# A change to a kernel

A Trainium2 kernel in raw Bass. Each change is traced through the code before it is run; then its result is given, and at the end why.

## The inputs

From the reference program:

~~~python
kernel_name = 'mk_flamingo_gated_d2_seqx_r8_b286d2'
~~~

The reference program's inputs, by name, type and shape:

~~~text
x: float32 [4, 256, 128]
ctx_512: float32 [4, 512, 64]
g_xattn: float32 [2]
g_ffn: float32 [2]
L0_xattn_Wk: float32 [128, 128]
L0_xattn_bk: float32 [128]
L0_xattn_Wq: float32 [128, 128]
L0_xattn_bq: float32 [128]
L0_xattn_Wv: float32 [128, 128]
L0_xattn_bv: float32 [128]
L0_xattn_Wck: float32 [64, 128]
L0_xattn_bck: float32 [128]
L0_xattn_Wcq: float32 [128, 128]
L0_xattn_bcq: float32 [128]
L0_xattn_Wcv: float32 [64, 128]
L0_xattn_bcv: float32 [128]
L0_xattn_Wp: float32 [128, 128]
L0_xattn_bp: float32 [128]
L0_ffn_gate_w: float32 [8, 128]
L0_ffn_wi_gate: float32 [8, 512, 128]
L0_ffn_wi_up: float32 [8, 512, 128]
L0_ffn_wo: float32 [8, 128, 512]
L1_xattn_Wq: float32 [128, 128]
L1_xattn_bq: float32 [128]
L1_xattn_Wk: float32 [64, 128]
L1_xattn_bk: float32 [128]
L1_xattn_Wv: float32 [64, 128]
L1_xattn_bv: float32 [128]
L1_ffn_Wg: float32 [8, 128]
L1_ffn_bg: float32 [8]
L1_ffn_w1: float32 [8, 256, 128]
L1_ffn_w2: float32 [8, 128, 128]
~~~

## The kernel

This version passes the check below. Parts that the changes do not touch are left out, as marked.

~~~python
from contextlib import ExitStack
import concourse.bass as bass
from concourse import mybir
F32 = mybir.dt.float32
BF16 = mybir.dt.bfloat16
U32 = mybir.dt.uint32
ALU = mybir.AluOpType
ACT = mybir.ActivationFunctionType
AX = mybir.AxisListType
P = 128
BANK = 512
EPS = 1e-5
CAPACITY_FACTOR = 1.25
NEG = -1.0e30
Q_PART = (0, 0, 0, 1, 1, 2)
K_PART = (0, 1, 2, 0, 1, 0)
B_Q, B_CQ, B_K = range(3)
def flamingo_gated_kernel(nc, a, out):
    B, S, D = a["x"].shape
    SC, DC = a["ctx_512"].shape[1:]
    H = 16
    HD = D // H
    SCALE = float(HD) ** -0.5
    NT = B * S // P
    QT = S // P
    NC = B * SC // P
    CT = SC // P
    TOK = B * S
    E = a["L0_ffn_gate_w"].shape[0]
    NF0 = a["L0_ffn_wi_gate"].shape[1] // P
    NF1 = a["L1_ffn_w1"].shape[1] // 2 // P
    CAPACITY = max(int(TOK / E * CAPACITY_FACTOR), 1)
    assert D == P and QT == 2 and CT == 4 and NF1 == 1 and NF0 == 4 and E == 8 and HD == 8
    PAIR, PAR = H // 2, 2
    NPROD = len(Q_PART)
    GROUP = 64 // HD
    M_ROW = NPROD
    QW = 2 * S
    KW = S + SC
    XW = QW + KW
    HA = HD + 1
    QUAD = 4
    ZW = 4 * (D + 1)
    NPT = 2 * 3 * QUAD
    P_BATCHES = 3
    S2_BANK, S2_RING = 4, 3
    ctx = ExitStack()
    with ctx:
        def sb(name, shape, dt=F32):
            return ctx.enter_context(nc.sbuf_tensor(name, shape, dt))
        def sem(name):
            return ctx.enter_context(nc.semaphore(name))
        x_sb = sb("x_sb", [P, NT, D])
        w_q = sb("w_q", [P, D])
        w_k = sb("w_k", [P, D])
        w_cq = sb("w_cq", [P, D])
        w_v = sb("w_v", [P, D])
        w_p = sb("w_p", [P, D])
        w_ck = sb("w_ck", [DC + 1, D])
        w_cv = sb("w_cv", [DC + 1, D])
        w1_q = sb("w1_q", [P, D])
        w1_k = sb("w1_k", [DC + 1, D])
        w1_v = sb("w1_v", [DC + 1, D])
        w_perm = sb("w_perm", [P, 4, D])
        b_perm = sb("b_perm", [3, D])
        b_rows = sb("b_rows", [3, D])
        b1_row = sb("b1_row", [1, D])
# ... lines 68 to 74 stand in the diff
        gates = sb("gates", [P, 4])
        tanh_g = sb("tanh_g", [P, 4])
# ... lines 77 to 84 stand in the diff
        half_neg = sb("half_neg", [P, NT])
        table = sb("table", [P, 1])
        bp_g = sb("bp_g", [P, D])
        ln_stats = sb("ln_stats", [P, NT, 6])
        ln_mv = sb("ln_mv", [P, NT, 2])
        ln_rstd = sb("ln_rstd", [P, NT])
        h_rows = sb("h_rows", [P, NT, D + 1])
        h_sb = h_rows[:, :, 0:D]
        h_t = sb("h_t", [P, TOK])
        c_t = sb("c_t", [DC + 1, NC * P])
        qk = sb("qk", [P, 2, XW])
        qk_r = sb("qk_r", [P, 2, XW])
        parts = sb("parts", [P, B, 3, XW], BF16)
        qcat = sb("qcat", [P, B, PAIR, QW], BF16)
        kcat = sb("kcat", [P, B, PAIR, KW], BF16)
        zeros = sb("zeros", [P, ZW])
        v_aug = sb("v_aug", [P, NT + NC, H, HA])
        N_P_PARTS = P_BATCHES * 3 * XW // (2 * BANK)
        N_P_MORE = NPT - 2 * (2 * XW // BANK) - N_P_PARTS
        p_more = sb("p_more", [P, N_P_MORE * BANK])
        p_slots = [x.rearrange("p (s n) -> p s n", n=BANK)[:, i, :]
                   for x, m in ((qk[:, :, :].rearrange("p s n -> p (s n)"), 2 * XW // BANK),
                                (qk_r[:, :, :].rearrange("p s n -> p (s n)"), 2 * XW // BANK),
                                (p_more[:, :], N_P_MORE),
                                (parts[:, 0:P_BATCHES].rearrange("p b c n -> p (b c n)")[:, 0:N_P_PARTS * 2 * BANK]
                                 .bitcast(F32), N_P_PARTS)) for i in range(m)]
        ot_sb = sb("ot_sb", [P, BANK])
        nmax = sb("nmax", [P, 2, QT, PAR, PAIR // 2, 2])
        nmax_r = sb("nmax_r", [P, QT * PAR, PAIR])
        nmax_p = sb("nmax_p", [P, 2, QT * PAR, 3, PAIR], BF16)
        nmax_t = sb("nmax_t", [2 * PAR * 3 * PAIR // 2, 2, S], BF16)
        o_sb = sb("o_sb", [P, 2, 2 * QT, QUAD, HA])
        o_rec = sb("o_rec", [P, 2, 2 * QT, QUAD])
        o_n = sb("o_n", [P, 2, 2 * QT, QUAD, HD])
        y_sb, y_t = h_sb, h_t
        x1_sb = sb("x1_sb", [P, NT, D])
        c_sb = x1_sb[:, :, :].rearrange("p t (u d) -> p (t u) d", d=DC)
        lg = sb("lg", [P, NT, E])
        top = sb("top", [P, NT, 8])
        top_i = sb("top_i", [P, NT, 8], U32)
        top_f = sb("top_f", [P, 2, NT])
        gap = sb("gap", [P, NT])
        e_gap = sb("e_gap", [P, NT])
        w_top = sb("w_top", [P, 2, NT])
        pick = sb("pick", [P, 2, NT, E])
        pick_b = sb("pick_b", [P, 2, NT, E], BF16)
        comb = sb("comb", [P, NT, E])
        def q_place(first, n):
            return qcat[:, :].rearrange("p a b n -> p (a b n)").bitcast(F32)[:, first:first + n]
        def k_place(slot, first, n):
            return kcat[:, slot].rearrange("p b n -> p (b n)").bitcast(F32)[:, first:first + n]
        EW = 3 * NF0 * P
        N_SPARE = 2
        assert KW * PAIR // 2 == 2 * EW
        SLOTS = 2 * CAPACITY
        NST = 3
        ST_ROWS = (P, P, SLOTS - 2 * P)
        assert 0 < ST_ROWS[2] <= P and SLOTS % 64 == 0
        HALF = D // 2
        assert ST_ROWS[2] == HALF
        ZROWS = E * SLOTS
        rows_in = nc.dram_tensor("rows_in", [ZROWS, D + 1], F32, kind="Internal").ap()
        rows_back = nc.dram_tensor("rows_back", [2 * TOK, D], F32, kind="Internal").ap()
        slot_base = sb("slot_base", [P, 2, NT])
        cnt = sb("cnt", [P, 2, NT])
        chosen = sb("chosen", [P, 2, NT, E])
        valid = sb("valid", [P, 2, NT])
        slot = sb("slot", [P, 2, NT])
        put_f = sb("put_f", [P, 2, NT])
        put_at = sb("put_at", [P, 2, NT], U32)
        rank_off = sb("rank_off", [P, NST])
        back_f = sb("back_f", [P, E, 3])
        back_at = sb("back_at", [P, E, 3], U32)
        spare = parts[:, :, :, :].rearrange("p b c n -> p (b c n)").bitcast(F32)
        xs = spare[:, 0:E * 3 * (D + 1)].rearrange("p (e t d) -> p e t d", e=E, t=3)
        raw1_f = spare[:, E * 3 * (D + 1):E * 3 * (D + 1) + N_SPARE * EW]
        def raw_f(e):
            return k_place(e // 2, e % 2 * EW, EW) if e < E - N_SPARE else raw1_f[:, (e - E + N_SPARE) * EW:(e - E + N_SPARE + 1) * EW]
        def w_t_f(e):
            return k_place(3, e * EW, EW) if e < 2 else raw_f(e - 2)
        raw = [raw_f(e).rearrange("p (m n d) -> p m n d", m=3, n=NF0) for e in range(E)]
        w_t = [w_t_f(e).rearrange("p (m f) -> p m f", m=3) for e in range(E)]
        hh = q_place(0, 2 * NF0 * SLOTS).rearrange("p (s f k) -> p s f k", s=2, f=NF0)
        hh1 = q_place(0, 2 * BANK).rearrange("p (s k) -> p s k", s=2)
        xs_t = p_more[:, 0:2 * SLOTS].rearrange("p (s k) -> p s k", s=2)
# ... lines 170 to 175 stand in the diff
        v1 = q_place(AFTER_HH + 6 * D + NC * P, NC * D).rearrange("p (t d) -> p t d", t=NC)
        q1_t = qk[:, :, SC:SC + BANK]
        raw1 = raw1_f.rearrange("p (e m d) -> p e m d", e=E, m=3)
        w1_t = k_place(0, 0, E * 3 * P).rearrange("p (e m f) -> p e m f", e=E, m=3)
        p1 = qk[:, :, 0:SC]
        p1_t = qk_r[:, :, 0:SC]
        s1_nmax = sb("s1_nmax", [P, NT])
        s1_sum = sb("s1_sum", [P, NT])
        s1_rec = sb("s1_rec", [P, NT])
        psum = ctx.enter_context(nc.psum_tensor("psum", [P, 8 * BANK], F32))
        def bank(i, n=1):
            return psum[:, i * BANK:(i + n) * BANK]
        in_x = [sem(f"in_x{i}") for i in range(2)]
        in_ctx = [sem(f"in_ctx{i}") for i in range(2)]
        in_wck = sem("in_wck")
        in_wq = sem("in_wq")
        in_w = sem("in_w")
        wide_in = sem("wide_in")
        in_late = sem("in_late")
        consts = sem("consts")
        zero_in = sem("zero_in")
        pad_in = [sem(f"pad_in{n}") for n in range(B)]
        perm_in = sem("perm_in")
        tanh_in = sem("tanh_in")
        stats_in = [sem(f"stats_in{i}") for i in range(4)]
        rstd_in = [sem(f"rstd_in{i}") for i in range(4)]
        h_in = [sem(f"h_in{i}") for i in range(4)]
        job_done = sem("job_done")
        job_act = sem("job_act")
        high_act = sem("high_act")
        rest_in = sem("rest_in")
        mid_in = sem("mid_in")
        parts_in = sem("parts_in")
        early_in = sem("early_in")
        self_in = sem("self_in")
        cat_in = [sem(f"cat_in{n}") for n in range(B)]
        s1_full = sem("s1_full")
        s1_free = sem("s1_free")
        split_in = sem("split_in")
        mrow_in = [sem(f"mrow_in{n}") for n in range(2 * B)]
        s2_full = sem("s2_full")
        p_in = sem("p_in")
        masked = sem("masked")
        pv_done = sem("pv_done")
        ot_in = sem("ot_in")
        o_full = sem("o_full")
        o_clear = sem("o_clear")
        y_tail = sem("y_tail")
        rec_in = sem("rec_in")
        y_in = sem("y_in")
        xb_in = sem("xb_in")
        yt_full = sem("yt_full")
        yt_in = sem("yt_in")
        gw_in = sem("gw_in")
        proj_full = sem("proj_full")
        x1_in = sem("x1_in")
        x3_in = sem("x3_in")
        x4_in = sem("x4_in")
        ht_full = [sem(f"ht_full{i}") for i in range(4)]
        ht_act = [sem(f"ht_act{i}") for i in range(4)]
        ht_dve = [sem(f"ht_dve{i}") for i in range(4)]
        lg_full = [sem(f"lg_full{i}") for i in range(2)]
        gap_in = [sem(f"gap_in{i}") for i in range(2)]
        e_gap_in = [sem(f"e_gap_in{i}") for i in range(2)]
        pick_in = sem("pick_in")
        zeroed = sem("zeroed")
        put_in = sem("put_in")
        back_in = sem("back_in")
        put_out = sem("put_out")
        xs_in = [sem(f"xs_in{e}") for e in range(E)]
        xt_full = sem("xt_full")
        xt_in = sem("xt_in")
        eo_out = [sem(f"eo_out{i}") for i in range(2)]
        got_in = [sem(f"got_in{s}") for s in range(2)]
        count_full = sem("count_full")
        raw_in = [sem(f"raw_in{e}") for e in range(E)]
        raw1_in = sem("raw1_in")
        tr_full = [sem(f"tr_full{i}") for i in range(2)]
        wt_in = [sem(f"wt_in{i}") for i in range(2)]
        gu_full = [sem(f"gu_full{i}") for i in range(2)]
# ... lines 256 to 275 left out
            def link(ins):
                count[0] += 1
                ins.then_inc(s, 1)
                eng.wait_ge(s, count[0])
# ... lines 280 to 307 left out
        for n in range(NPART):
            u = units_of(n)
            if n:
                u.insert(TURN_LAG, ("turn", n - 1))
            pass1 += u
        pass1.append(("turn", NPART - 1))
        turn_at = {u[1]: i for i, u in enumerate(pass1) if u[0] == "turn"}
        split_after = {b: max(i for i, u in enumerate(pass1) if u[0] != "turn" and u[1] == b)
# ... lines 316 to 324 left out
        NHT = TOK // BANK
        TPH = BANK // P
        EARLY = 3 * QT
        EARLY_AT = dict(rows=81, project=83, turn=89, router=91, count=94)
# ... lines 329 to 381 left out
        for step in range(STEPS * (NG + 1)):
            if step < STEPS * NG:
                for par in range(PAR):
                    s2_place[2 * step + par] = len(s2_place) + len(ot_place)
# ... lines 386 to 392 left out
        def _(sp):
# ... lines 394 to 439 left out
                    for m, w in enumerate(expert_weights(e)):
                        sp.dma_start(raw[e][:, m, :, :], w).then_inc(raw_in[e], 16)
            lay_out_batch(1)
            pad(1)
            pad(2)
            zero_rows = [(rows_in, ZW), (rows_back, 4 * D)]
            for n in range(NPART):
                sp.wait_ge(s1_free, turn_at[n] + 1)
                for par in range(PAR):
                    r = 3 * PP * 2 * par
                    first = 64 * par + M_ROW
                    dst = qcat[first:first + 2 * GROUP + 1:GROUP, n // 2]
                    if n % 2 == 0 and par == 0:
                        sp.wait_ge(pad_in[n // 2], 16 * 4)
                    sp.dma_start(dst[:, PP * (n % 2):PP * (n % 2 + 1), :],
                                 nmax_t[r:r + 3 * PP * 2, n % 2, :]).then_inc(mrow_in[n], 16)
                if n == 0:
                    lay_out_batch(2)
                if n == 1:
                    load_late()
                    pad(3)
                    lay_out_batch(3)
                if n in (2, 3):
                    for rows, w in zero_rows[n - 2:n - 1]:
                        n_each = rows.shape[0] * rows.shape[1] // P // w
                        sp.dma_start(rows.rearrange("r d -> (r d)").rearrange("(p m w) -> p m w", p=P, w=w),
                                     zeros[:, 0:w].unsqueeze(1).to_broadcast([P, n_each, w])).then_inc(zeroed, 16)
                if n >= 4 and n % 2 == 0:
                    load_experts(n // 2 - 2)
            load_experts(2)
            sp.wait_ge(pv_done, NG)
            load_experts(3)
            sp.wait_ge(put_out, 16 * 2 * NT)
            for e in range(E):
                first = e * SLOTS
                sp.dma_start(xs[:, e, 0:2, :], rows_in[first:first + 2 * P, :].rearrange("(p t) d -> p t d", t=2))\
                    .then_inc(xs_in[e], 16)
                sp.dma_start(xs[0:ST_ROWS[2], e, 2, :], rows_in[first + 2 * P:first + SLOTS, :]).then_inc(xs_in[e], 16)
            w1 = a["L1_ffn_w1"].rearrange("e (m p) d -> m p e d", m=2)
            raw1_of = [w1[0], w1[1], a["L1_ffn_w2"].rearrange("e d f -> d e f")]
            sp.wait_ge(tr_full[0], 3 * E)
            for m in range(3):
                sp.dma_start(raw1[:, :, m, :], raw1_of[m]).then_inc(raw1_in, 16)
            for i in range(2):
                sp.wait_ge(eo_out[i], 16 * 3 * (E // 2))
            back = rows_back.rearrange("(k t p) d -> k p t d", k=2, p=P)
            for s in range(NHT):
                half = slice(s * TPH, (s + 1) * TPH)
                for k in range(2):
                    sp.dma_start(got[:, k, half, :], back[k, :, half, :]).then_inc(got_in[s], 16)
            out_v = out.rearrange("b (t p) d -> p (b t) d", p=P)
            for s in range(NHT):
                sp.wait_ge(x4_in, s + 1)
                sp.dma_start(out_v[:, s * TPH:(s + 1) * TPH, :], x_sb[:, s * TPH:(s + 1) * TPH, :]).then_inc(stored, 16)
            sp.wait_ge(stored, 16 * NHT)
        @block.gpsimd
        def _(pool):
            link = linker(pool, pool_step)
            made = [0]
            def const(ins):
                made[0] += 1
                ins.then_inc(consts, 1)
                pool.wait_ge(consts, made[0])
            link(pool.memset(ident[:, :], 0.0))
            const(pool.affine_select(out=ident[:, :], in_=ident[:, :], pattern=[[-1, P]], compare_op=ALU.not_equal,
                                     fill=1.0, base=0, channel_multiplier=1))
            const(pool.memset(half_neg[:, :], -0.5))
            const(pool.memset(c_t[DC:DC + 1, 0:SC], 1.0))
            pool.memset(ones_b[:, :], 1.0).then_inc(zero_in, 1)
            def rstd_group(i, first, end):
                tiles = slice(first, end)
                pool.wait_ge(stats_in[i], end)
                link(pool.tensor_scalar(ln_rstd[:, tiles], ln_mv[:, tiles, 1], EPS, None, ALU.add))
                pool.tensor_tensor(ln_rstd[:, tiles], ln_rstd[:, tiles], half_neg[:, tiles],
                                   ALU.pow).then_inc(rstd_in[i], 1)
            def rstd(i):
                for first, end in groups_of(i):
                    rstd_group(i, first, end)
            rstd_group(0, *groups_of(0)[0])
            pool.wait_ge(rstd_in[0], 1)
# ... lines 520 to 529 stand in the diff
            const(pool.iota(iota_e[:, :], pattern=[[1, E]], base=0, channel_multiplier=0,
                            allow_small_or_imprecise_dtypes=True))
            const(pool.iota(h_rows[:, :, D], pattern=[[P, NT]], base=1, channel_multiplier=1,
                            allow_small_or_imprecise_dtypes=True))
            link(pool.iota(rank_off[:, 0:2], pattern=[[1, 2]], base=0, channel_multiplier=2,
                           allow_small_or_imprecise_dtypes=True))
            const(pool.iota(rank_off[:, 2:3], pattern=[[1, 1]], base=2 * P, channel_multiplier=1,
                            allow_small_or_imprecise_dtypes=True))
            link(pool.tensor_scalar(rank_off[:, :], rank_off[:, :], CAPACITY - 0.5, float(TOK), ALU.is_ge, ALU.mult))
            const(pool.tensor_scalar(rank_off[:, :], rank_off[:, :], -1.0, None, ALU.add))
            for k in range(2):
                const(pool.memset(slot_base[:, k, :], float(k * CAPACITY - 1)))
            const(pool.memset(v_aug[:, :, :, HD:HA], 1.0))
            for b in range(SPLIT_DVE, B):
                pool.wait_ge(high_act, b - SPLIT_DVE + 1)
                pool.wait_ge(rest_in, b)
                pool.wait_ge(parts_in, SPLIT_DVE)
                pool.tensor_tensor(qk_r[:, b % 2, :], qk[:, b % 2, :], parts[:, b, 0, :],
                                   ALU.subtract).then_inc(rest_in, 1)
                pool.wait_ge(mid_in, b - SPLIT_DVE + 1)
                pool.tensor_tensor(parts[:, b, 2, :], qk_r[:, b % 2, :], parts[:, b, 1, :],
                                   ALU.subtract).then_inc(parts_in, 1)
            def normalise(n):
                pool.wait_ge(rec_in, n + 1)
                link(pool.tensor_tensor(o_n[:, n % 2].rearrange("p k h d -> p (k h) d"),
                                        o_sb[:, n % 2].rearrange("p k h d -> p (k h) d")[:, :, 0:HD],
                                        o_rec[:, n % 2].rearrange("p k h -> p (k h)").unsqueeze(2)
                                        .to_broadcast([P, 2 * QT * QUAD, HD]), ALU.mult))
                b, at = n // (H // QUAD), n % (H // QUAD) * QUAD * HD
                pool.tensor_tensor(y_sb[:, QT * b:QT * (b + 1), at:at + QUAD * HD],
                                   o_n[:, n % 2, 0:QT].rearrange("p t h d -> p t (h d)"),
                                   o_n[:, n % 2, QT:2 * QT].rearrange("p t h d -> p t (h d)"),
                                   ALU.add).then_inc(y_in, 1)
            def add_bias():
                pool.wait_ge(in_late, 16 * N_IN_LATE)
                pool.wait_ge(tanh_in, 1)
                link(pool.tensor_tensor(b_p[:, :], b_p[:, :], bp_v[:, :], ALU.add))
                link(pool.tensor_scalar(bp_g[:, :], b_p[:, :], tanh_g[:, 0:1], None, ALU.mult))
                pool.tensor_tensor(x1_sb[:, :, :], x_sb[:, :, :], bp_g[:, :].unsqueeze(1).to_broadcast([P, NT, D]),
                                   ALU.add).then_inc(xb_in, 1)
            def split_max(n):
                pool.wait_ge(s1_free, split_after[n] + 1)
                whole = nmax[:, n % 2].rearrange("p t r q k -> p (t r) (q k)")
                part = [nmax_p[:, n % 2, :, i, :] for i in range(3)]
                link(pool.tensor_copy(part[0], whole))
                link(pool.tensor_tensor(nmax_r[:, :, :], whole, part[0], ALU.subtract))
                link(pool.tensor_copy(part[1], nmax_r[:, :, :]))
                pool.tensor_tensor(part[2], nmax_r[:, :, :], part[1], ALU.subtract).then_inc(split_in, 1)
            split_before = {}
            for n in range(SPLIT_POOL, NPART):
                head = next(x for x in range(0, NHEAD, 2) if pass1_before(3 * x // 2) > split_after[n])
                split_before.setdefault(head, []).append(n)
            for head in range(NHEAD):
                for n in split_before.get(head, ()):
                    split_max(n)
                if head == 5 * QUAD:
                    add_bias()
                pool.wait_ge(p_in, s2_place[unit_of(head, 0)] + 1)
                diag = p_slots[unit_of(head, 0) % NPT].rearrange("p (c q) -> p c q", q=P)[:, 0:3:2, :]
                pool.affine_select(out=diag, in_=diag, pattern=[[0, 2], [1, P]], compare_op=ALU.is_ge, fill=0.0,
                                   base=0, channel_multiplier=-1).then_inc(masked, 1)
                if head % QUAD == QUAD - 1 and 3 * QUAD <= head < (TAIL + 3) * QUAD:
                    normalise(head // QUAD - 3)
                if head == RSTD_AFTER:
                    rstd_group(1, *groups_of(1)[0])
            def put(t, k):
                pool.indirect_dma_start(out=rows_in[0:E * SLOTS, :],
                                        out_offset=bass.IndirectOffsetOnAxis(ap=put_at[:, k, t:t + 1], axis=0),
                                        in_=h_rows[:, t, :], in_offset=None, bounds_check=E * SLOTS - 1,
                                        oob_is_err=False).then_inc(put_out, 16)
            pool.wait_ge(zeroed, 16 * N_ZERO)
            pool.wait_ge(put_in, 1)
            for i in range(2 * EARLY):
                if i == RSTD_PUT:
                    rstd_group(1, *groups_of(1)[1])
                put(i // 2, i % 2)
            pool.wait_ge(put_in, 2)
            for t in range(EARLY, NT):
                for k in range(2):
                    put(t, k)
# ... lines 610 to 621 left out
        def _(act):
# ... lines 623 to 636 left out
            for j, (kind, i) in enumerate(jobs):
# ... lines 638 to 650 left out
                if (kind, i) == ("v", 2):
                    act.wait_ge(in_w, 16 * N_IN_W)
                    act.wait_ge(zero_in, 2)
                    act.activation(bv_wide[:, :], zeros[:, 0:D], ACT.Identity, bias=bv_col[:, :]).then_inc(wide_in, 1)
# ... lines 655 to 658 left out
                if kind == "ct":
                    act.activation(c_t[0:DC, i * BANK:(i + 1) * BANK], src[0:DC, :], ACT.Copy).then_inc(job_act, 1)
# ... lines 661 to 695 left out
            for i in range(N_P_PARTS):
                for n in range(i * 2 * BANK // (3 * XW), ((i + 1) * 2 * BANK - 1) // (3 * XW) + 1):
# ... lines 698 to 705 left out
            for u in range(3 * NHEAD):
                head, w = 2 * (u // 6) + u % 2, (S + P if u % 6 < 2 else BANK)
# ... lines 708 to 719 left out
            def take_ht(i):
                act.wait_ge(ht_full[i], 1)
                act.activation(h_t[:, 0:BANK], bank(0), ACT.Copy).then_inc(ht_act[i], 1)
# ... lines 723 to 767 left out
            for j in range(2 * B):
                act.wait_ge(kv1_full, j + 1)
                src = bank(KV1_BANK[j])
                if j < B:
                    act.activation(k1_t[:, j * BANK:(j + 1) * BANK], src, ACT.Copy).then_inc(kv1_act, 1)
# ... lines 773 to 793 left out
        def _(dve):
            link = linker(dve, dve_step)
            def permute(dst, src):
                dve.tensor_copy(dst.rearrange("k (par d pair) -> k par d pair", pair=PAIR, par=PAR),
                                src[:, :].rearrange("k (pair par d) -> k par d pair", pair=PAIR, par=PAR))\
# ... lines 799 to 824 left out
            def split(b, first, end, last):
                cols = slice(first, end)
# ... lines 827 to 866 left out
            for i, u in enumerate(pass1):
                dve.wait_ge(s1_full, i + 1)
                src = bank(2 * (i % 2), 2)
                if u[0] == "turn":
                    if u[1] >= 2:
                        dve.wait_ge(mrow_in[u[1] - 2], 16 * PAR)
                    dve.tensor_copy(nmax_t[:, u[1] % 2, :],
                                    src[0:2 * PAR * 3 * PP, 0:S // 2].bitcast(BF16)).then_inc(s1_free, 1)
                else:
# ... lines 876 to 879 left out
                    dve.tensor_reduce(dst[:, :, n * g:n * (g + 1)],
                                      src.rearrange("p (r q k) -> p r q k", r=PAR, q=n),
# ... lines 882 to 909 left out
            def add_projected(number, place, at, first, end):
                rows = x1_sb[:, first:end, :].rearrange("p t d -> p (t d)")
                dve.wait_ge(proj_full, number)
                dve.scalar_tensor_tensor(out=rows, in0=bank(place)[:, at:at + (end - first) * P], scalar=tanh_g[:, 0:1], in1=rows,
                                         op0=ALU.mult, op1=ALU.add).then_inc(x1_in, 1)
            def take_ht(i):
                dve.wait_ge(ht_full[i], 2)
                dve.tensor_copy(h_t[:, BANK:TOK], bank(1)).then_inc(ht_dve[i], 1)
            def choose(layer, group=0, first=0, end=NT):
                tiles, n = slice(first, end), end - first
# ... lines 920 to 972 left out
            def ways_back():
                for e in range(E):
                    dve.wait_ge(xs_in[e], 16 * 2)
                for rows, tiles in ((slice(0, P), slice(0, 2)), (slice(0, ST_ROWS[2]), slice(2, NST))):
                    number = xs[rows, :, tiles, D]
                    f, n = back_f[rows, :, tiles], tiles.stop - tiles.start
                    link(dve.tensor_scalar(f, number, 0.0, FAR, ALU.is_equal, ALU.mult))
                    link(dve.tensor_tensor(f, f, number, ALU.add))
                    link(dve.tensor_tensor(f, f, rank_off[rows, tiles].unsqueeze(1)
                                           .to_broadcast([rows.stop, E, n]), ALU.add))
                    dve.tensor_copy(back_at[rows, :, tiles], f).then_inc(back_in, 1)
            def routed_experts():
# ... lines 985 to 1000 left out
                for s in range(NHT):
                    dve.wait_ge(got_in[s], 16 * 2)
                    for t in halves(s):
                        ins = dve.scalar_tensor_tensor(out=x_sb[:, t, :], in0=got[:, 0, t, :],
# ... lines 1005 to 1007 left out
                    for t in halves(s):
                        ins = dve.scalar_tensor_tensor(out=x_sb[:, t, :], in0=got[:, 1, t, :],
# ... lines 1010 to 1013 left out
            def dense_experts():
                def take_down(n):
# ... lines 1016 to 1028 left out
                    if e == E - 1:
                        dve.wait_ge(dn_taken[1], n + 1)
                        half = slice(s * TPH, (s + 1) * TPH)
# ... lines 1032 to 1109 left out
                link(dve.reciprocal(s1_rec[:, t:t + 1], s1_sum[:, t:t + 1]))
                link(dve.tensor_tensor(s1_rec[:, t:t + 1], s1_rec[:, t:t + 1], tanh_g[:, 1:2], ALU.mult))
                if t >= 1:
                    add_values(t - 1)
                if t == NT - 2:
                    normalise(3, 0, x1_sb)
            add_values(NT - 1)
            dense_experts()
        @block.tensor
        def _(pe):
            pe.wait_ge(consts, 1)
            def project(j):
                kind, i = jobs[j]
                before = [n for n in range(j) if job_bank[n] == job_bank[j]]
                if before:
                    wait_taken(pe, before[-1])
                dst = bank(job_bank[j])
                if kind == "xt":
                    for t in range(QT * i, QT * i + QT):
                        pe.wait_ge(h_in[0], t + 1)
                        ins = pe.transpose(dst[:, (t % QT) * P:(t % QT + 1) * P], h_sb[:, t, :], ident[:, :])
                elif kind == "ct":
                    pe.wait_ge(in_ctx[min(i, 1)], 16)
                    for t in range(4 * i, 4 * i + 4):
                        ins = pe.transpose(dst[0:DC, (t % 4) * P:(t % 4 + 1) * P], c_sb[:, t, :], ident[:, :])
                elif kind == "bias":
                    pe.wait_ge(perm_in, 5)
                    ins = pe.transpose(dst[:, 0:3], b_perm[:, :], ident[0:3, 0:3])
                elif kind == "q":
                    wait_taken(pe, job_at("xt", i))
                    for c in range(2):
                        ins = pe.matmul(dst[:, c * S:(c + 1) * S], w_perm[:, c, :],
                                        h_t[:, i * S:(i + 1) * S], start=True, stop=True)
                elif kind == "k":
                    ins = pe.matmul(dst[:, 0:S], w_perm[:, 2, :],
                                    h_t[:, i * S:(i + 1) * S], start=True, stop=True)
                elif kind == "ck":
                    wait_taken(pe, job_at("ct", i))
                    pe.wait_ge(consts, 3 if i == 0 else 4)
                    if i == 0:
                        pe.wait_ge(perm_in, 1)
                    ins = pe.matmul(dst, w_perm[0:DC + 1, 3, :],
                                    c_t[:, i * SC:(i + 1) * SC], start=True, stop=True)
                elif kind == "v":
                    if i == 0:
                        pe.wait_ge(in_w, 16 * N_IN_W)
                    for t in range(QT):
                        tok = (QT * i + t) * P
                        ins = pe.matmul(dst[:, t * P:(t + 1) * P], h_t[:, tok:tok + P], w_v[:, :],
                                        start=True, stop=True)
                elif kind == "bv":
                    pe.wait_ge(wide_in, 1)
                    ins = pe.matmul(dst[:, 0:D], bv_wide[:, :], w_p[:, :], start=True, stop=True)
                else:
                    for t in range(CT):
                        tok = (CT * i + t) * P
                        ins = pe.matmul(dst[:, t * P:(t + 1) * P], c_t[:, tok:tok + P], w_cv[:, :],
                                        start=True, stop=True)
                ins.then_inc(job_done, 1)
            for j in range(N_FIRST):
                project(j)
            def pass1_unit(i):
                u = pass1[i]
                if i >= 2:
                    pe.wait_ge(s1_free, i - 1)
                first = 2 * (i % 2)
                if u[0] == "turn":
                    pe.wait_ge(split_in, u[1] + 1)
                    for t in range(QT):
                        dst = bank(first)[0:2 * PAR * 3 * PP, t * P // 2:(t + 1) * P // 2].bitcast(BF16)
                        src = nmax_p[:, u[1] % 2, PAR * t:PAR * t + PAR].rearrange("p r c q -> p (r c q)")
                        ins = pe.transpose(dst, src, ident_b[:, :])
                    ins.then_inc(s1_full, 1)
                    return
                kind, part, t, g = u
                b = part // 2
                if kind == "cross" and t == 0 and g == 0:
                    pe.wait_ge(cat_in[b], 16 * 2 * NPROD)
                    pe.wait_ge(pad_in[b], 16 * 4)
                if kind == "late" and part == 0:
# ... lines 1190 to 1200 stand in the diff
                        q, k = qcat[half, b, heads * g + n], kcat[half, b, heads * g + n]
                        dst = bank(first + par)
                        if kind == "cross":
                            ins = pe.matmul(dst, q[:, S + t * P:S + (t + 1) * P], k[:, S:KW], start=True, stop=True)
                        elif kind == "late":
                            ins = pe.matmul(dst[:, n * S:(n + 1) * S], q[:, P:S], k[:, 0:S], start=False, stop=True,
                                            skip_group_check=True)
                        else:
                            ins = pe.matmul(dst[:, n * P:(n + 1) * P], q[:, 0:P], k[:, 0:P], start=False, stop=True,
                                            skip_group_check=True)
                ins.then_inc(s1_full, 1)
            def scores2(step):
                pair, part = step // 3, step % 3
                b, g = pair // PAIR, pair % PAIR
                place = s2_place[2 * step + 1]
                if place >= S2_RING:
                    pe.wait_ge(p_in, place - S2_RING + 1)
                if g % PP == 0 and part == 0:
                    pe.wait_ge(mrow_in[pair // PP], 16 * PAR)
                for c in range(2):
                    for par in range(PAR):
                        half = slice(64 * par, 64 * par + 64)
                        dst, q, k = s2_bank(s2_place[2 * step + par]), qcat[half, b, g], kcat[half, b, g]
                        if part > 0:
                            key = S + (2 * (part - 1) + c) * P
                            ins = pe.matmul(dst[:, c * S:(c + 1) * S], k[:, key:key + P], q[:, S:QW],
                                            start=True, stop=True)
                        elif c == 0:
                            ins = pe.matmul(dst[:, 0:S], k[:, 0:P], q[:, 0:S], start=True, stop=True)
                        else:
                            ins = pe.matmul(dst[:, S:S + P], k[:, P:S], q[:, P:S], start=True, stop=True)
                        if c == 1:
                            ins.then_inc(s2_full, 1)
            def values(n, r, heads=range(QUAD)):
                part = 0 if r < 2 else 1 + (r - 2) // 2
                if r == 0:
                    if n <= TAIL:
                        pe.wait_ge(ot_in, n)
                    else:
                        pe.wait_ge(ot_in, n - 1)
                    pe.wait_ge(o_clear, 1 + int(n > TAIL))
                    pe.wait_ge(masked, QUAD * n + heads[-1] + 1)
                if n == NG - 1:
                    pe.wait_ge(p_in, s2_place[unit_of(QUAD * n + heads[-1], part)] + 1)
                elif r == 2:
                    pe.wait_ge(p_in, s2_place[3 * QUAD * (n + 1) - 1] + 1)
                for j in heads:
                    head = QUAD * n + j
                    b, h = head // H, head % H
                    p = p_slots[unit_of(head, part) % NPT]
                    if r < 2:
                        p = p[:, (0 if r == 0 else S):(S if r == 0 else S + P)]
                        cols, v = slice(r * P, S), QT * b + r
                    else:
                        c = r - 2
                        p = p[:, (c % 2) * S:(c % 2 + 1) * S]
                        cols, v = slice(S, 2 * S), NT + CT * b + c
                    ins = pe.matmul(bank(o_bank(n))[32 * j:32 * j + HA, cols], v_aug[:, v, h, :], p,
                                    start=r in (0, 2), stop=r in (1, ROUNDS - 1), skip_group_check=True)
                if r == ROUNDS - 1 and heads[-1] == QUAD - 1:
                    ins.then_inc(pv_done, 1)
            def turn_values(n):
                pe.wait_ge(ot_in, n + 1)
                if n < TAIL:
                    if ot_place[n] >= S2_RING:
                        pe.wait_ge(p_in, ot_place[n] - S2_RING + 1)
                    dst = s2_bank(ot_place[n])
                else:
                    pe.wait_ge(s1_free, len(pass1))
                    if n > TAIL:
                        pe.wait_ge(y_tail, n - TAIL)
                    dst = bank(TURN_BANK)
                for k in range(2 * QT):
                    ins = pe.transpose(dst[:, k * P:(k + 1) * P], ot_sb[:, k * P:(k + 1) * P], ident[:, :])
                ins.then_inc(o_full, 1)
            ROUNDS = 2 + CT
            wait_taken(pe, max(j for j in range(N_FIRST) if job_bank[j] < 4))
            done = 0
            while done < pass1_before(0):
                if done == 2:
# ... lines 1281 to 1312 left out
            def count_rows(group, first, end):
# ... lines 1314 to 1316 left out
                pe.matmul(dst, upto_b[:, :], pick_b[:, :, first:end, :], start=True, stop=False, skip_group_check=True)
                for d in range(1, end):
                    skip = max(d - first, 0)
                    ins = pe.matmul(dst[:, :, skip:n, :], ones_b[:, 0:P], pick_b[:, :, first + skip - d:end - d, :],
                                    start=False, stop=(d == end - 1), skip_group_check=True)
                ins.then_inc(count_full, 1)
            def route_early(step):
                if step == EARLY_AT["rows"]:
# ... lines 1325 to 1336 left out
                elif step == EARLY_AT["turn"]:
# ... lines 1338 to 1394 left out
            def routed_experts():
# ... lines 1396 to 1403 left out
                def go_down(e):
# ... lines 1405 to 1412 left out
                    for f in range(NF0):
                        for side in range(2):
                            first = f * P + side * HALF
                            ins = pe.matmul(bank(6)[side * HALF:(side + 1) * HALF, 2 * D:2 * D + HALF],
                                            hh[:, e % 2, f, 2 * P:SLOTS], w_t[e][:, 2, first:first + HALF],
                                            start=(f == 0), stop=(f == NF0 - 1), skip_group_check=True)
# ... lines 1419 to 1439 left out
            def dense_experts():
# ... lines 1441 to 1450 left out
                for i, (s, e) in enumerate(UNITS1):
# ... lines 1452 to 1457 left out
                    for m in range(2):
                        ins = pe.matmul(bank(2 + 2 * (i % 2) + m), w1_t[:, e, m, :],
                                        h_t[:, s * BANK:(s + 1) * BANK], start=True, stop=True)
# ... lines 1461 to 1502 left out
            for s in range(NHT):
                pe.wait_ge([ht_act, ht_dve][s][2], 1)
                pe.matmul(bank(4 + s), w1_q[:, :], h_t[:, s * BANK:(s + 1) * BANK],
# ... lines 1506 to 1558 left out
~~~

## The check

Each version is built for the chip and then run in the instruction-level simulator with its race detector on. The run must end, and the outputs must be finite and agree with the reference within bounds. A version can fail by a data race, a semaphore race, a deadlock, NaN or inf, wrong values, a read of memory that it has not written, or a refusal by the build. The simulator fills memory that was never written with NaN and refuses most reads of bytes that still belong to an earlier tile. The race detector takes semaphore waits and drains, with what follows from them, as order. Queue order serves between TensorE's matmuls and transposes, except in the row-tile case below; on another engine it does not order a compute instruction's write after an earlier compute instruction's read, whatever the distance. It also counts as data races, when nothing orders them, two engines on one PSUM bank and 32-partition quadrant, reads included; two matmuls from different row tiles of one tiling mode into one bank and quadrant; and two Pool instructions in which different Q7 cores both read or both write the same 16 partitions, the cores being counted from each operand's start partition. A wait on an engine's compute instruction covers its earlier compute instructions. Most reads of SBUF or PSUM bytes last written under another tensor's name are refused, padding included.

## Change 1, to the kernel above

~~~diff
--- before.py
+++ after.py
@@ -68,7 +68,6 @@
         b_col = sb("b_col", [P, 3])
         b1_col = sb("b1_col", [P, 1])
         bv_col = sb("bv_col", [P, 1])
-        bv_wide = sb("bv_wide", [P, D])
         bp_v = sb("bp_v", [P, D])
         b_p = sb("b_p", [P, D])
         b_g = sb("b_g", [P, E])
@@ -77,8 +76,9 @@
         gw_rows = sb("gw_rows", [E, 2, D])
         gw_t = sb("gw_t", [P, 2, E])
         ident = sb("ident", [P, P])
-        ident_b = sb("ident_b", [P, P], BF16)
-        mask_b = sb("mask_b", [P, P], BF16)
+        ident_w = sb("ident_w", [P, 2 * P], BF16)
+        mask_w = sb("mask_w", [P, 2 * P], BF16)
+        ident_b = ident_w[:, P // 2:P // 2 + P]
         upto_b = sb("upto_b", [P, P], BF16)
         ones_b = sb("ones_b", [P, KW], BF16)
         iota_e = sb("iota_e", [P, E])
@@ -170,6 +170,7 @@
         AFTER_HH = 2 * NF0 * SLOTS
         eo = q_place(AFTER_HH, 2 * 3 * D).rearrange("p (s t d) -> p s t d", s=2, t=3)
         got = sb("got", [P, 2, NT, D])
+        bv_wide = got[:, 0, 0, :]
         k1_t = q_place(AFTER_HH + 6 * D, NC * P)
         sg = qk_r[:, :, SC:SC + BANK]
         acc = k_place(3, 0, NT * D).rearrange("p (t d) -> p t d", t=NT)
@@ -520,10 +521,11 @@
             const(pool.memset(c_t[DC:DC + 1, SC:NC * P], 1.0))
             for first, end in groups_of(0)[1:]:
                 rstd_group(0, first, end)
+            link(pool.memset(ident_w[:, :], 0.0))
             const(pool.tensor_copy(ident_b[:, :], ident[:, :]))
-            link(pool.memset(mask_b[:, :], 0.0))
-            const(pool.affine_select(out=mask_b[:, :], in_=mask_b[:, :], pattern=[[-1, P]], compare_op=ALU.is_ge,
-                                     fill=NEG, base=0, channel_multiplier=1))
+            link(pool.memset(mask_w[:, :], 0.0))
+            const(pool.affine_select(out=mask_w[:, :], in_=mask_w[:, :], pattern=[[-1, 2 * P]],
+                                     compare_op=ALU.is_ge, fill=NEG, base=P // 2, channel_multiplier=1))
             pool.wait_ge(zero_in, 2)
             const(pool.affine_select(out=upto_b[:, :], in_=ones_b[:, 0:P], pattern=[[1, P]], compare_op=ALU.is_ge,
                                      fill=0.0, base=0, channel_multiplier=-1))
@@ -1190,11 +1192,15 @@
                     pe.wait_ge(self_in, 16 * NPROD)
                 heads = {"cross": 1, "late": 2, "early": 4}[kind]
                 if kind != "cross":
-                    for par in range(PAR):
-                        dst, w = bank(first + par), BANK // heads
+                    w = BANK // heads
+                    for turn in range(2):
                         for n in range(heads):
-                            pe.matmul(dst[:, (n + 1) * w - P:(n + 1) * w], ident_b[:, :], mask_b[:, :],
-                                      start=(n == 0), stop=False, skip_group_check=True)
+                            for par in range(PAR):
+                                rows = slice(64 * par, 64 * par + 64)
+                                shift = slice(64 * (1 + par - turn), 64 * (1 + par - turn) + P)
+                                pe.matmul(bank(first + par)[:, (n + 1) * w - P:(n + 1) * w], ident_w[rows, shift],
+                                          mask_w[rows, shift], start=(turn == 0 and n == 0), stop=False,
+                                          skip_group_check=True)
                 for n in range(heads):
                     for par in range(PAR):
                         half = slice(64 * par, 64 * par + 64)
~~~

### Trace

1. The diff, hunk by hunk.
- Hunk 1 removes the SBUF tensor `bv_wide` [128, 128] fp32.
- Hunk 2 replaces `ident_b` and `mask_b` by `ident_w` and `mask_w`, each [128, 256] bf16. `ident_b` becomes the view `ident_w[:, 64:192]`.
- Hunk 3 makes `bv_wide` the view `got[:, 0, 0, :]`.
- Hunk 4, Pool queue: adds `link(pool.memset(ident_w...))`; the mask is built over 256 columns with `base=P // 2`. Semaphores `pool_step` and `consts`.
- Hunk 5, `pass1_unit` on TensorE: each 128-row mask matmul into `bank(first + par)` becomes two 64-row matmuls (`turn` 0 and 1) on partitions `64 * par` onward, with column window `shift`.

2. Space. Per partition 512 bytes go with `bv_wide`, and 256 + 256 come with the two wider tensors. The total is unchanged.

3. Contents of `ident_w`. The memset is linked, so `pool.wait_ge(pool_step, count)` orders it before `tensor_copy(ident_b[:, :], ident[:, :])`. The result is `ident_w[p, c] = 1` where `c = p + 64`, else 0. All 256 columns are written under the name `ident_w`. The view starts 128 bytes into the row, aligned for bf16. Input and output both start at partition 0, so the Q7 cores keep the same 16 partitions in each instruction. The "turn" transpose reads `ident_b[:, :]`, still a 128 by 128 identity.

4. Count on `consts`. In order: ident 1, `half_neg` 2, `c_t` 3 and 4, `ident_b` 5, mask 6, `upto_b` 7. The added memset increments `pool_step`, not `consts`, so the numbers stand. `linker` counts its own waits with `count[0] += 1`. The mask's `affine_select` still gives 6, and it follows its linked memset. The TensorE wait on `consts` before the mask matmuls is in lines left out; the increments it counts are unmoved.

5. Contents of `mask_w`. The old condition was `p - c >= 0` keeps 0, else `NEG`. The new one is `64 + p - c >= 0` keeps 0. So `mask_w[p, c] = NEG` where `c > p + 64`.

6. Values of the new matmuls. With `s = 64 * (1 + par - turn)` and `k` in 0..63, partition is `64 * par + k`. Output `[m, j]` sums `ident_w[p, s + m] * mask_w[p, s + j]`. The identity term is 1 where `s + m = p + 64`, that is `m = k + 64 * turn`. The mask term is `NEG` where `s + j > p + 64`, that is `j > k + 64 * turn = m`.
- par 0, turn 0: s = 64, columns 64:192, rows m 0..63.
- par 0, turn 1: s = 0, columns 0:128, rows m 64..127.
- par 1, turn 0: s = 128, columns 128:256, rows m 0..63.
- par 1, turn 1: s = 64, columns 64:192, rows m 64..127.
Every window lies inside 256 columns. The two turns together give `NEG` for `j > m`, the old mask. The other 64 rows of each turn receive exact zeros, since 0 times a finite `NEG` is 0.

7. Written-bits. Does `start=(turn == 0 and n == 0)` cover both banks? `par` is the inner loop, so at turn 0, n 0 each of `bank(first)` and `bank(first + 1)` gets one starting matmul. The Trainium skill, page "PSUM — Partial Sum Buffer", states that such a matmul clears the bits of the whole bank on the quadrants it writes, and that later ones overwrite where the bit is clear and add where it is set. The output has 128 partitions, so all four quadrants are cleared.
- "late": heads 2, w 256. Turn 0 writes columns 128:256 and 384:512, overwriting. Turn 1 adds onto the same columns. The score matmuls on `dst[:, n * S:(n + 1) * S]` then overwrite 0:128 and 256:384 and add on the masked columns.
- "early": heads 4, w 128. Turn 0 writes 0:128 up to 384:512, turn 1 adds, the scores add.
No second start falls in a bank within a unit, so no partial sum is lost.

8. Row tiles in one bank. Could two row tiles of one mode now meet in a bank without a wait? Within a unit, every new matmul into `bank(first + par)` has both operands on `rows = slice(64 * par, 64 * par + 64)`, the same as `half` in the score matmuls that follow. Bank `first` sees only row tile 0, bank `first + 1` only row tile 64. With `first` equal to 0 or 2, even banks take tile 0 and odd banks tile 64 on every trip, "cross" units included. The same page warns that different row tiles must not write one bank together; here they write different banks. The "turn" transpose uses all 128 rows into `bank(first)`, and reuse of a bank pair is held by `pe.wait_ge(s1_free, i - 1)`, which follows the VectorE read and so `s1_full` of unit `i - 2`. That wait stands above the new loop. The first units come after `wait_taken(pe, max(j ... if job_bank[j] < 4))`.

9. Completion. `ins.then_inc(s1_full, 1)` sits on the last score matmul, and a wait on a compute instruction covers the earlier compute instructions of its engine. The replaced block held no wait or increment. Operands are bf16 in SBUF, both starting at partition 0 or 64, with 128 stationary columns, 128 moving columns and an fp32 PSUM output: legal by the tile-position rule in the Trainium skill, page "TensorE: Matmul & The Clock Gate", which ties the row to the operands' start partition.

10. `bv_wide` inside `got`. ScalarE writes it with `act.activation(bv_wide[:, :], zeros[:, 0:D], ...).then_inc(wide_in, 1)`, and the "bv" job reads it after `pe.wait_ge(wide_in, 1)`. Write and read use the tensor `got`. Shape is [128, 128] fp32 as before.

11. Can the later load overwrite it too early? The DMA `got[:, k, half, :]` with s 0, k 0 covers these bytes. SP issues it after `sp.wait_ge(pv_done, NG)` and `sp.wait_ge(tr_full[0], 3 * E)`, both TensorE increments, which cover earlier TensorE instructions. The place of the "bv" job in the queue is partly in lines left out. The printed lines tie it down another way: `add_bias` reads `bp_v` at `head == 5 * QUAD`, long before the puts that feed `sp.wait_ge(put_out, 16 * 2 * NT)`. The matmul's read therefore precedes the load, and the activation's write precedes the matmul through `wide_in`. The four loads rewrite all of `got` before `dve.wait_ge(got_in[s], 16 * 2)`. Any other use of `got` in lines left out cannot be traced.

12. Weighing. Values, written-bits, bounds and semaphore counts are preserved. The riskiest new access is the pair of 64-row tiles writing PSUM in alternation, closed by `rows = slice(64 * par, 64 * par + 64)` paired with `bank(first + par)`. Next is the alias in `got`, closed by `sp.wait_ge(tr_full[0], 3 * E)`. The version is expected to pass.

Verdict before the run: it passes the check (chance of passing: 88 in 100).

### Result

The version passed the check. It also gave the right result on a Trainium2 chip.

## Why change 1 passed

A near version failed with a data race:

~~~text
PsumBankConflict: PSUM bank conflict (core 0): PE WRITE(psum) and the earlier PE WRITE(psum) both use PSUM bank 0, partitions 0-31, and nothing orders them: the earlier instruction is PE instruction #68 and engine PE is only synchronized with PE instructions through #57. PSUM collision: two Tensor Engine matmuls from different row tiles (stationary operands at SBUF partitions 0 and 64, tiling mode 64x128) write the same PSUM bank quadrant (partitions 0-127 and 0-127) without ordering. The PE array runs different row tiles of one tiling mode concurrently; on trn2 this is NRT error 1004 (PSUM_COLLISION) at 4 or more fp32 columns per matmul and silently wrong sums at 1-2 columns.
[cut]
~~~

From that version to this one (the hunks that bear on the fault; 2 others are left out):

~~~diff
--- before.py
+++ after.py
@@ -78,6 +77,7 @@
         gw_t = sb("gw_t", [P, 2, E])
         ident = sb("ident", [P, P])
-        ident_b = sb("ident_b", [P, P], BF16)
-        mask_b = sb("mask_b", [P, P], BF16)
+        ident_w = sb("ident_w", [P, 2 * P], BF16)
+        mask_w = sb("mask_w", [P, 2 * P], BF16)
+        ident_b = ident_w[:, P // 2:P // 2 + P]
         upto_b = sb("upto_b", [P, P], BF16)
         ones_b = sb("ones_b", [P, KW], BF16)
@@ -521,8 +522,9 @@
             for first, end in groups_of(0)[1:]:
                 rstd_group(0, first, end)
+            link(pool.memset(ident_w[:, :], 0.0))
             const(pool.tensor_copy(ident_b[:, :], ident[:, :]))
-            link(pool.memset(mask_b[:, :], 0.0))
-            const(pool.affine_select(out=mask_b[:, :], in_=mask_b[:, :], pattern=[[-1, P]], compare_op=ALU.is_ge,
-                                     fill=NEG, base=0, channel_multiplier=1))
+            link(pool.memset(mask_w[:, :], 0.0))
+            const(pool.affine_select(out=mask_w[:, :], in_=mask_w[:, :], pattern=[[-1, 2 * P]],
+                                     compare_op=ALU.is_ge, fill=NEG, base=P // 2, channel_multiplier=1))
             pool.wait_ge(zero_in, 2)
             const(pool.affine_select(out=upto_b[:, :], in_=ones_b[:, 0:P], pattern=[[1, P]], compare_op=ALU.is_ge,
@@ -1195,7 +1197,8 @@
                         for n in range(heads):
                             for par in range(PAR):
-                                rows = slice(64 * (par ^ turn), 64 * (par ^ turn) + 64)
-                                pe.matmul(bank(first + par)[:, (n + 1) * w - P:(n + 1) * w], ident_b[rows, :],
-                                          mask_b[rows, :], start=(turn == 0 and n == 0), stop=False,
+                                rows = slice(64 * par, 64 * par + 64)
+                                shift = slice(64 * (1 + par - turn), 64 * (1 + par - turn) + P)
+                                pe.matmul(bank(first + par)[:, (n + 1) * w - P:(n + 1) * w], ident_w[rows, shift],
+                                          mask_w[rows, shift], start=(turn == 0 and n == 0), stop=False,
                                           skip_group_check=True)
                 for n in range(heads):
~~~

The weakest place is the new mask loop in `pass1_unit`, where 64-row matmuls write PSUM in alternation with only queue order between them. The deciding rule comes from the Trainium skill, page "PSUM — Partial Sum Buffer", and the message repeats it: matmuls from different row tiles of one tiling mode must not write one bank and quadrant unordered.

The near version used `rows = slice(64 * (par ^ turn), 64 * (par ^ turn) + 64)`. For par 0, `bank(first + par)` took row tile 0 at turn 0 and row tile 64 at turn 1. That fits the message: bank 0, stationary operands at SBUF partitions 0 and 64, mode 64x128. The message names only the earlier instruction, #68; the turn 1 matmuls on tile 64 are unordered against both the turn 0 matmuls and the score matmuls on tile 0, and the message does not say which pair it met.

This version fixes `rows = slice(64 * par, 64 * par + 64)`, the same as `half` in the score matmuls, so the 64-row matmuls of a bank share one row tile. The other half of the mask comes through `shift` over the 256 columns of `ident_w` and `mask_w`: windows start at 64, 0, 128, 64, giving output rows `k + 64 * turn`. The added `link(pool.memset(ident_w[:, :], 0.0))` writes the margins those windows read, and `base=P // 2` keeps `NEG` at `j > m`. The chip run gave the right result as well.

The trace in hindsight. Step 8 decided it: it paired `rows = slice(64 * par, 64 * par + 64)` with `bank(first + par)`, the line whose other form collided in the near version. Steps 6 and 7 secured the values and written-bits. One sentence of step 11 is loose: each `dve.wait_ge(got_in[s], 16 * 2)` counts only the two loads of half `s`, not all four, and the increments of `tr_full[0]` that the step assigns to TensorE are not printed. Step 4 rested on left-out lines for TensorE's wait on `consts` before the mask matmuls. Step 11 rested on them for the place of the "bv" job and for other uses of `got`, and step 8 for `job_bank`. The pass with the race detector on settles these doubts for the check.

To carry over. When a 128-row matmul is split into 64-row tiles, list for each PSUM bank the start partition of the operands of every matmul that writes it between two waits. Where no wait or drain orders the matmuls, each bank and quadrant must see one row tile of that mode, and the constants read through shifted windows must be written wherever those windows read.
